# Role-conditioned adapter layers with attention and two MLP blocks over token sequences

A Trainium2 kernel in raw Bass, and a series of changes to it. Each change is traced through the code, then its result is given.

The kernel sorts 32 sequences by role into 10 chunks of four positions, runs adapter layer 0 per chunk, then attention and two MLPs over halves of 512 tokens (the second MLP takes its last half as two quarters of 256), then adapter layers 2 and 3 per chunk. `plan` makes one list of steps, and the tensor, scalar, vector and gpsimd engines each walk that list and run their own body for every step they know. The sync engine loads adapter weights into `WSLOTS` slots and MLP weight pieces into three `stage` buffers. The attention and MLP weights and their inputs are split into a high and a low half, and `split_matmul` adds three products per tile into one of eight PSUM banks. Counting semaphores order everything: a producer raises one per finished item, a consumer waits for the count it needs, and `take` keeps a bank until its last reader has raised its count.

## The inputs

The reference program's inputs, by name, type and shape:

~~~text
x: float32 [32, 32, 256]
itok_B_1_2: int32 [32]
itok_B_17_1546: int32 [32]
_lenS: int32 [32]
L0_cond_W_down: float32 [3, 256, 128]
L0_cond_b_down: float32 [3, 128]
L0_cond_W_up: float32 [3, 128, 256]
L0_cond_b_up: float32 [3, 256]
L0_cond_gamma: float32 [3, 256]
L0_cond_beta: float32 [3, 256]
L1_cond_Wq: float32 [256, 256]
L1_cond_Wk: float32 [256, 256]
L1_cond_Wv: float32 [256, 256]
L1_cond_Wp: float32 [256, 256]
L1_cond_bp: float32 [256]
L1_cond_cW1: float32 [256, 1024]
L1_cond_cb1: float32 [1024]
L1_cond_cW2: float32 [1024, 256]
L1_cond_cb2: float32 [256]
L1_cond_mW1: float32 [512, 1024]
L1_cond_mb1: float32 [1024]
L1_cond_mW2: float32 [1024, 256]
L1_cond_mb2: float32 [256]
L2_cond_W_down: float32 [3, 256, 128]
L2_cond_b_down: float32 [3, 128]
L2_cond_W_up: float32 [3, 128, 256]
L2_cond_b_up: float32 [3, 256]
L2_cond_gamma: float32 [3, 256]
L2_cond_beta: float32 [3, 256]
L3_cond_W_down: float32 [3, 256, 128]
L3_cond_b_down: float32 [3, 128]
L3_cond_W_up: float32 [3, 128, 256]
L3_cond_b_up: float32 [3, 256]
L3_cond_ln_w: float32 [3, 256]
L3_cond_ln_b: float32 [3, 256]
~~~

## The kernel

This version passes the check below. Parts that the changes do not touch are left out, as marked.

~~~python
from contextlib import ExitStack
import concourse.bass as bass
from concourse import mybir
F32 = mybir.dt.float32
F32R = mybir.dt.float32r
I32 = mybir.dt.int32
U32 = mybir.dt.uint32
ALU = mybir.AluOpType
ACT = mybir.ActivationFunctionType
X_AXIS = mybir.AxisListType.X
P = 128
B, S, D = 32, 32, 256
N = B * S
R = 3
KD = D // P
HID = 4 * D
JT = HID // P
HALF = N // 2
G = HALF // P
WB = P // S
CHUNKS = (B + R * (WB - 1)) // WB
POS = B + WB
LN_EPS = 1e-5
SCALE = float(D) ** -0.5
BD, GAMMA0, BETA0, GAMMA2, BETA2 = (0, 1, 2), 3, 5, 7, 9
PER_ROLE = 11
BP = PER_ROLE * R
CB1, CB2 = BP + KD, BP + KD + JT
MB1, MB2 = CB2 + KD, CB2 + KD + JT
ROWS = MB2 + KD
XSLOTS, YSLOTS, WSLOTS, TSLOTS = 3, 4, 4, 6
PROJECT_BANKS = 0, 4
PHASES = ((0, HALF), (HALF, HALF), (0, HALF), (HALF, HALF // 2), (HALF + HALF // 2, HALF // 2))
STAGE = 3
def plan():
    steps = [("order",), ("fold_transpose", 0), ("fold_transpose", 1), ("vectors",), ("fold", 0), ("fold_low", 0), ("load", 0, 0)]
    def ticks(stages, t, lo, hi):
        for name, late in stages:
            c = lo + t - late
            if lo <= c < hi:
                steps.append((name[:-1], int(name[-1]), c))
    first = (("up0", 1), ("center0", 2), ("down0", 0), ("turn0", 3), ("load0", -1))
    last_a = (("down2", 0), ("down3", 2), ("center2", 1))
    last_b = (("load2", -1), ("up2", 0), ("turn2", 1), ("up3", 2), ("finish3", 3))
    def tick0(t):
        ticks(first, t, 0, CHUNKS)
    for t in range(9):
        tick0(t)
    steps.extend([("split", 0), ("tokens", 0)])
    tick0(9)
    steps.extend([("project", 0)])
    tick0(10)
    steps.extend([("scores", 0)])
    tick0(11)
    steps.extend([("probs", 0), ("fold", 1)])
    tick0(12)
    steps.extend([("fold_low", 1), ("weights", 0), ("split", 1), ("mix", 0), ("tokens", 1), ("project", 1),
                  ("weights", 1), ("attend", 0), ("scores", 1), ("probs", 1), ("weights", 2), ("weights", 3)])
    steps.extend([("hidden", 0, j) for j in range(3)])
    steps.extend([("mix", 1)])
    steps.extend([("hidden", 0, j) for j in range(3, 5)])
    steps.extend([("attend", 1)])
    steps.extend([("hidden", 0, j) for j in range(5, 8)])
    steps.extend([("weights", 4), ("outer", 0, 0), ("weights", 5)])
    for j in range(JT):
        steps.append(("hidden", 1, j))
        if j in (1, 4):
            steps.append(("weights", 6 + (j == 4)))
    steps.extend([("outer", 1, 0), ("weights", 8)])
    for j in range(JT):
        steps.append(("hidden", 2, j))
        if j == 3:
            steps.append(("weights", 9))
    steps.extend([("outer", 2, 0)])
    starts = {0: 0, 1: 1, 2: 2, 3: 3, 4: 6, 5: 7, 6: 11, 7: 12, 8: 13, 9: 14}
    def half_tick(n):
        for name, late in (last_a, last_b)[n % 2]:
            for c, start in starts.items():
                if start == n // 2 - late:
                    steps.append((name[:-1], int(name[-1]), c))
    n = -1
    for phase in (3, 4):
        for unit in [("hidden", phase, j) for j in range(JT)] + [("outer", phase, q) for q in range(4)]:
            steps.append(unit)
            if unit != ("hidden", 3, 0):
                half_tick(n)
                n += 1
    while n < 2 * (starts[CHUNKS - 1] + 4):
        half_tick(n)
        n += 1
    return steps
def build(nc, a, out):
    steps = plan()
    with ExitStack() as ctx:
        at = [(nc.sbuf_base + 31) // 32 * 32]
        def place(name, shape, dt, offset=None):
            size = 4
            for n in shape[1:]:
                size *= n
            size = (size + 31) // 32 * 32
            if offset is None:
                offset = at[0]
                at[0] += size
            return nc.alloc_sbuf_tensor_at(name, shape, dt, offset=offset)
        def sem(name):
            return ctx.enter_context(nc.semaphore(name))
        bank = [ctx.enter_context(nc.psum_tensor(f"bank{b}", [P, 512], F32)) for b in range(8)]
# ... lines 108 to 236 left out
        vectors_ps = sem("vectors_ps")
        vectors_ready = sem("vectors_ready")
        chunk_vecs_ready = sem("chunk_vecs_ready")
        target_ready = sem("target_ready")
        wT_ps = sem("wT_ps")
        wT_ready = sem("wT_ready")
        fold_ps = sem("fold_ps")
        fold_high = sem("fold_high")
        fold_ready = sem("fold_ready")
        w_high = sem("w_high")
        w_ready = sem("w_ready")
        order_ready = sem("order_ready")
        sumA_ready = sem("sumA_ready")
        sumB_ready = sem("sumB_ready")
        dots_copied = sem("dots_copied")
        xT_ps = sem("xT_ps")
        resA_ready = sem("resA_ready")
        resB_ready = sem("resB_ready")
        xA_ready = sem("xA_ready")
        downA_ps = sem("downA_ps")
        hA_ready = sem("hA_ready")
        upA_ps = sem("upA_ps")
        varA_ready = sem("varA_ready")
        rstdA_ready = sem("rstdA_ready")
        normA_ready = sem("normA_ready")
        normA_T_ps = sem("normA_T_ps")
        x1_window = sem("x1_window")
        zB_ready = sem("zB_ready")
        downB_ps = sem("downB_ps")
        hB_ready = sem("hB_ready")
        upB_ps = sem("upB_ps")
# ... lines 268 to 294 left out
        def lane_a(layer, c):
            return c if layer == 0 else CHUNKS + c
        def chain_bank(layer, c):
            if layer == 0:
                return 4 + c % 3
            if layer == 2:
                return 4 + c % 2
            return 6 if c < 6 or c % 2 else 3
        def turn_bank(layer, c):
            return 7 if layer == 0 or c < 6 or c % 2 else 2
        def ring_bank(phase, j):
            return 2 + j % (3 if phase < 3 else 2)
        def first_final(c):
            return 1 + sum(WB * (c + 1) * S > tok for tok, _ in PHASES[3:])
        def half_of(phase):
            lo, width = PHASES[phase]
            return lo // HALF, slice(lo % HALF, lo % HALF + width)
        def rows(w, t):
            return a[w][t * P:(t + 1) * P, :]
        def four_tiles(w, t):
            return a[w][t * 4 * P:(t + 1) * 4 * P, :].rearrange("(k p) n -> p k n", p=P)
        def wide(slot):
            return stage[slot][:, :]
        def tiled(slot):
            return stage[slot][:, :].rearrange("p (k n) -> p k n", n=D)
        pieces = []
# ... lines 321 to 328 left out
        def filling(p):
            return (p + 2) % STAGE, (p + 2) // STAGE + 1
# ... lines 331 to 334 left out
        def _(sp):
# ... lines 336 to 338 left out
            for n, pair in enumerate((("L1_cond_Wq", "L1_cond_Wk"), ("L1_cond_Wv", "L1_cond_Wp"))):
                for m, w in enumerate(pair):
                    sp.dma_start(tiled(n)[:, KD * m:KD * (m + 1), :],
                                 a[w].rearrange("(k p) n -> p k n", p=P)).then_inc(stage_in[n], 16)
            def piece(p):
                slot, _ = filling(p)
                src, view, _ = pieces[p]
                if p == 1:
                    sp.wait_ge(wT_ps, 2)
                elif p == 2:
                    sp.wait_ge(fold_ps, KD)
                elif p > 2:
                    sp.wait_ge(w_ready, p - STAGE + 1)
                sp.dma_start(view(slot), src).then_inc(stage_in[slot], 16)
            role = []
            def adapter_weights(layer, c):
                if layer == 3:
                    slot, down, up, done = c % WSLOTS, wdB, wuB, wB_in
                    if c >= WSLOTS:
                        sp.wait_ge(upB_ps, c - WSLOTS + 1)
                else:
                    i = lane_a(layer, c)
                    slot, down, up, done = i % WSLOTS, wdA, wuA, wA_in
                    if i >= WSLOTS:
                        sp.wait_ge(upA_ps, i - WSLOTS + 1)
                r = role[c]
                sp.dma_start(down[slot][:, :, :],
                             a[down_w[layer]].rearrange("r (k p) n -> r p k n", p=P)[bass.ds(r, 1), :, :, :]
                             .rearrange("r p k n -> (r p) k n")).then_inc(done[slot], 16)
                sp.dma_start(up[slot][:, :],
                             a[up_w[layer]][bass.ds(r, 1), :, :].rearrange("r p n -> (r p) n")).then_inc(done[slot], 16)
            sp.wait_ge(constants, 1)
            for n, w in enumerate(("L0_cond_b_up", "L2_cond_b_up", "L3_cond_b_up")):
                sp.dma_start(bu_rows[32 * n:32 * n + R, :], a[w]).then_inc(bu_in, 16)
            sp.wait_ge(chunks_ready, 1)
            for c in range(CHUNKS):
                role.append(sp.value_load(chunk_role_i[0:1, c:c + 1], min_val=0, max_val=R - 1))
                adapter_weights(0, c)
                if c in (1, 4):
                    piece((1, 4).index(c))
            for name, w in (("gamma3", "L3_cond_ln_w"), ("beta3", "L3_cond_ln_b")):
                sp.dma_start(table[name][:, :, :], a[w].partition_broadcast(P)).then_inc(tables_in, 16)
            piece(2)
            piece(3)
            for c in range(WSLOTS):
                adapter_weights(2, c)
                adapter_weights(3, c)
            for p in range(4, len(pieces)):
                piece(p)
            for c in range(WSLOTS, CHUNKS):
                adapter_weights(2, c)
                adapter_weights(3, c)
        @block.tensor
        def _(pe):
            read = [None] * 8
            def take(b, done, value):
                if read[b]:
                    pe.wait_ge(*read[b])
                read[b] = (done, value)
            def split_matmul(dst, w, x, first, last):
                pe.matmul(dst, w[0], x[0], start=first, stop=False)
                pe.matmul(dst, w[0], x[1], start=False, stop=False)
                return pe.matmul(dst, w[1], x[0], start=False, stop=last)
            def vectors():
                pe.wait_ge(constants, 1)
                pe.wait_ge(vectors_in, 7 * 16)
                pe.wait_ge(mlp_vectors_in, 5 * 16)
                take(0, vectors_ready, 1)
                pe.transpose(bank[0][:, 0:ROWS], vec_rows[:, :], ident[0:ROWS, 0:ROWS]).then_inc(vectors_ps, 1)
            def find_order():
                pe.wait_ge(sorts_ready, 1)
                pe.wait_ge(spread_ready, 1)
                take(1, order_ready, 1)
                for n in range(2):
                    mm = pe.matmul(bank[1][:, n * POS:(n + 1) * POS], spread[:, n, :], sorts[:, :],
                                   start=True, stop=True)
                mm.then_inc(order_ps, 1)
            def fold_transpose(part):
                pe.wait_ge(constants, 1)
                for n, (slot, half) in ((0, (0, 0)), (1, (0, 1))) if part == 0 else ((2, (1, 0)),):
                    pe.wait_ge(stage_in[slot], 32)
                    take(2 + n, wT_ready, n + 1)
                    for i in range(KD):
# ... lines 422 to 424 left out
                    tr.then_inc(wT_ps, 1)
            def fold(n):
                left, right = (("q", "k"), ("v", None))[n]
                take(2 * n + 1, fold_ready, n + 1)
# ... lines 429 to 434 left out
                mm.then_inc(fold_ps, 1)
            def load(layer, c):
                if layer:
                    return
# ... lines 439 to 464 left out
            def up(layer, c):
                dst = bank[chain_bank(layer, c)][:, 0:D]
                if layer == 3:
                    pe.wait_ge(resB_ready, c + 1)
                    h, w, done = hB[c % XSLOTS], wuB[c % WSLOTS], upB_ps
                else:
                    i = lane_a(layer, c)
                    pe.wait_ge(hA_ready if layer == 0 else resA_ready, c + 1)
                    h, w, done = hA[i % XSLOTS], wuA[i % WSLOTS], upA_ps
                if c == 0 and layer == 0:
                    pe.wait_ge(bu_ready, 1)
                    pe.wait_ge(hot_ready, 1)
                lo = 32 * (0, 2, 3).index(layer)
                pe.matmul(dst, hot[lo:lo + R, c, :], bu[0][lo:lo + R, :], start=True, stop=False)
                pe.matmul(dst, hot[lo:lo + R, c, :], bu[1][lo:lo + R, :], start=False, stop=False)
                pe.matmul(dst, h[:, :], w[:, :], start=False, stop=True).then_inc(done, 1)
# ... lines 481 to 487 left out
            def windows_done(h):
                pe.wait_ge(x1_window, KD * (6 if h == 0 else CHUNKS))
            def tokens(h):
                windows_done(h)
                for q in range(2):
# ... lines 493 to 498 left out
                    tr.then_inc(tokens_ps, 1)
            def pair(base, w, x, done, read_by, h):
                for m in range(KD):
                    take(base + m, read_by, KD * h + m + 1)
                    for k in range(KD):
                        mm = split_matmul(bank[base + m][:, :], [v[:, k, m * P:(m + 1) * P] for v in w],
                                          [v[:, k, :] for v in x], k == 0, k == KD - 1)
                    mm.then_inc(done, 1)
            def project(h):
                pe.wait_ge(fold_ready, 1)
                pe.wait_ge(x1_split, h + 1)
                pair(PROJECT_BANKS[h], wqk, x1, project_ps, y_ready, h)
            def scores(h):
                pe.wait_ge(y_ready, KD * (h + 1))
                take(2, dots_copied, h + 1)
# ... lines 514 to 518 left out
                mm.then_inc(scores_ps, 1)
            def mix(h):
                pe.wait_ge(tokens_ready, 2 * (h + 1))
                pe.wait_ge(probs_ready, h + 1)
                for m in range(KD):
# ... lines 524 to 527 left out
                    mm.then_inc(mix_ps, 1)
            def attend(h):
                pe.wait_ge(fold_ready, 2)
                pe.wait_ge(z_ready, KD * (h + 1))
                pair(0, wvp, z, attend_ps, ao_ready, h)
            def hidden(phase, j):
                (h, cols), n = half_of(phase), phase * JT + j
                b = ring_bank(phase, j)
                take(b, g_high, n + 1)
                if phase < 2:
                    pe.wait_ge(w_ready, KD)
                    pe.wait_ge(ao_ready, KD * (h + 1))
                    w, x = cw1, [(ao[h], k) for k in range(KD)]
                else:
                    pe.wait_ge(w_ready, 8)
                    pe.wait_ge(cms_ready, KD * (h + 1))
                    w, x = mw1, [(ao[h], k) for k in range(KD)] + [(cms[h], k) for k in range(KD)]
                for k, (v, kk) in enumerate(x):
                    mm = split_matmul(bank[b][:, 0:PHASES[phase][1]], [u[:, k, j * P:(j + 1) * P] for u in w],
                                      [u[:, kk, cols] for u in v], k == 0, k == len(x) - 1)
                mm.then_inc(hidden_ps, 1)
            def outer(phase, part):
                w = cw2 if phase < 2 else mw2
                if part == 0:
                    for m in range(KD):
                        if phase < 2:
                            take(m, cms_full_ready, KD * phase + m + 1)
                        else:
                            take(m, x2_ready, KD * (phase - 2) + m + 1)
                    pe.wait_ge(w_ready, 4 if phase < 2 else 10)
                tiles = range(JT) if phase < 3 else range(2 * part, 2 * part + 2)
                width = PHASES[phase][1]
                for k in tiles:
                    pe.wait_ge(g_ready, phase * JT + k + 1)
                    for m in range(KD):
                        mm = split_matmul(bank[m][:, 0:width], [v[:, k, m * P:(m + 1) * P] for v in w],
                                          [v[:, k, 0:width] for v in g], k == 0, k == JT - 1)
                        if k == JT - 1:
                            mm.then_inc(outer_ps, 1)
            do = {"vectors": vectors, "order": find_order, "fold_transpose": fold_transpose, "fold": fold,
                  "load": load, "down": down, "up": up, "turn": turn, "tokens": tokens, "project": project, "scores": scores, "mix": mix, "attend": attend,
                  "hidden": hidden, "outer": outer}
            for name, *args in steps:
                if name in do:
                    do[name](*args)
        @block.scalar
        def _(act):
# ... lines 575 to 585 left out
            first_tok = []
            def vectors():
                act.wait_ge(hot_col_ready, 1)
                act.copy(hot[:, :, :], hot_col[:, :].unsqueeze(2).to_broadcast([P, CHUNKS, P])).then_inc(hot_ready, 1)
                act.wait_ge(chunks_ready, 1)
                act.wait_ge(vectors_ps, 1)
                act.copy(vecs[:, :], bank[0][:, 0:ROWS]).then_inc(vectors_ready, 1)
            def fold_transpose(part):
                for n, w in ((0, "q"), (1, "k")) if part == 0 else ((2, "v"),):
                    act.wait_ge(wT_ps, n + 1)
                    act.copy(wT[w][:, :, :].rearrange("p t n -> p (t n)"), bank[2 + n][:, :]).then_inc(wT_ready, 1)
            def fold(n):
                act.wait_ge(fold_ps, n + 1)
                act.copy((wqk, wvp)[n][0][:, :, :].rearrange("p k n -> p (k n)"), bank[2 * n + 1][:, :]).then_inc(fold_high, 1)
            def load(layer, c):
                if layer:
                    return
                act.wait_ge(xT_ps, c + 1)
                if c >= XSLOTS:
                    act.wait_ge(downA_ps, c - XSLOTS + 1)
                act.copy(xA[c % XSLOTS][:, :, :].rearrange("p k n -> p (k n)"),
                         bank[chain_bank(0, c)][:, 0:D]).then_inc(xA_ready, 1)
                first_tok.append(act.value_load(start_tok_i[0:1, c:c + 1], min_val=0, max_val=N))
            def down(layer, c):
                src = bank[chain_bank(layer, c)][:, D:D + P]
                if layer == 3:
                    act.wait_ge(downB_ps, c + 1)
                    if c >= XSLOTS:
                        act.wait_ge(upB_ps, c - XSLOTS + 1)
                    if c >= YSLOTS:
                        act.wait_ge(out_done[c % YSLOTS], 16 * (c // YSLOTS))
# ... lines 617 to 661 left out
            def project(h):
                if h:
                    act.wait_ge(scores_ps, h)
                for m in range(KD):
                    act.wait_ge(project_ps, KD * h + m + 1)
                    act.copy(y_T[:, m, :], bank[PROJECT_BANKS[h] + m][:, :]).then_inc(y_ready, 1)
            def scores(h):
                act.wait_ge(dots_ready, h + 1)
                act.activation(weighed[:, :, :].rearrange("p g n -> p (g n)"),
                               dots[:, :, :].rearrange("p g n -> p (g n)"), ACT.Exp, scale=SCALE).then_inc(exp_ready, 1)
# ... lines 672 to 677 left out
            def attend(h):
                for m in range(KD):
                    act.wait_ge(attend_ps, KD * h + m + 1)
                    act.activation(ao[h][0][:, m, :], bank[m][:, :], ACT.Identity,
                                   bias=vecs[:, BP + m:BP + m + 1]).then_inc(ao_high, 1)
# ... lines 683 to 709 left out
        def _(dve):
            own = [0]
            def link(ins):
                own[0] += 1
                ins.then_inc(dve_own, 1)
                dve.wait_ge(dve_own, own[0])
            def find_windows():
                dve.wait_ge(constants, 2)
                link(dve.tensor_scalar(past[:, :], seq_from[:, :], part_col[:, 0:1], None, ALU.is_le))
                link(dve.tensor_reduce(seq_col[:, :], past[:, :], X_AXIS, ALU.add))
                dve.scalar_tensor_tensor(out=tok_col[:, :], in0=seq_col[:, :], scalar=-float(S), in1=part_col[:, :],
                                         op0=ALU.mult, op1=ALU.add)
                dve.tensor_scalar(tok_spare[:, :], seq_col[:, :], -float(S), -float(N), ALU.mult, ALU.add)
                dve.wait_ge(ids_in, 48)
                link(dve.tensor_scalar(roles[:, :], roles_i[:, :], 0.0, float(R - 1), ALU.max, ALU.min))
                link(dve.tensor_scalar(key_col[:, 0:1], role_col_i[:, 0:1], 0.0, float(R - 1), ALU.max, ALU.min))
                link(dve.tensor_scalar(key_col[:, 0:1], key_col[:, 0:1], float(B), part_col[0:B, :], ALU.mult, ALU.add))
                link(dve.scalar_tensor_tensor(out=keys[:, :], in0=roles[:, :], scalar=float(B),
                                              in1=pos_row[:, 0:B], op0=ALU.mult, op1=ALU.add))
                link(dve.tensor_scalar(below[:, :], keys[0:B, :], key_col[:, 0:1], None, ALU.is_lt))
                link(dve.tensor_reduce(pos_col[:, :], below[:, :], X_AXIS, ALU.add))
                dve.tensor_scalar(sorts[:, :], pos_row[0:B, :], pos_col[:, 0:1], None,
                                  ALU.is_equal).then_inc(sorts_ready, 1)
                link(dve.tensor_tensor(is_role[:, :, :], roles[:, :].unsqueeze(1).to_broadcast([P, R, B]),
                                       role_row[:, :, :], ALU.is_equal))
                link(dve.tensor_reduce(count[:, :], is_role[:, :, :], X_AXIS, ALU.add))
                link(dve.tensor_tensor(more[:, :, :], count[:, :].unsqueeze(2).to_broadcast([P, R, 8]),
                                       four_row[:, :, :], ALU.is_gt))
                link(dve.tensor_reduce(wins[:, :], more[:, :, :], X_AXIS, ALU.add))
                dve.tensor_scalar(ends4[:, 0:1], wins[:, 0:1], float(WB), None, ALU.mult)
                dve.scalar_tensor_tensor(out=short[:, :], in0=wins[:, 0:2], scalar=-float(WB),
                                         in1=count[:, 0:2], op0=ALU.mult, op1=ALU.add)
                link(dve.tensor_scalar(ends4[:, 1:2], wins[:, 1:2], wins[:, 0:1], float(WB), ALU.add, ALU.mult))
                link(dve.tensor_tensor(later[:, :, :], chunk4_row[:, :].unsqueeze(1).to_broadcast([P, 2, CHUNKS]),
                                       ends4[:, :].unsqueeze(2).to_broadcast([P, 2, CHUNKS]), ALU.is_ge))
                link(dve.tensor_tensor(chunk_role[:, :], later[:, 0, :], later[:, 1, :], ALU.add))
                dve.tensor_copy(chunk_role_i[:, :], chunk_role[:, :])
                dve.tensor_scalar(hot_col[:, :], chunk_role[:, :], tok_col[:, 0:1], None,
                                  ALU.is_equal).then_inc(hot_col_ready, 1)
                link(dve.scalar_tensor_tensor(out=start[:, :], in0=later[:, 0, :], scalar=short[:, 0:1],
                                              in1=chunk4_row[:, :], op0=ALU.mult, op1=ALU.add))
                link(dve.scalar_tensor_tensor(out=start[:, :], in0=later[:, 1, :], scalar=short[:, 1:2],
                                              in1=start[:, :], op0=ALU.mult, op1=ALU.add))
                link(dve.tensor_scalar(start[:, :], start[:, :], float(B), None, ALU.min))
                dve.tensor_scalar(start_tok_i[:, :], start[:, :], float(S), None, ALU.mult).then_inc(chunks_ready, 1)
                link(dve.tensor_tensor(reach[:, :, :], pos_row[:, :].unsqueeze(1).to_broadcast([P, CHUNKS, POS]),
                                       start[:, :].unsqueeze(2).to_broadcast([P, CHUNKS, POS]), ALU.subtract))
            def find_order():
                dve.wait_ge(order_ps, 1)
                link(dve.scalar_tensor_tensor(out=reach[:, :, :], in0=reach[:, :, :], scalar=seq_col[:, 0:1],
                                              in1=bank[1][:, 0:POS].unsqueeze(1).to_broadcast([P, CHUNKS, POS]),
                                              op0=ALU.is_equal, op1=ALU.mult))
                link(dve.tensor_reduce(seq_at[:, :], reach[:, :, :], X_AXIS, ALU.add))
                dve.tensor_scalar(from_row_i[:, :], seq_at[:, :], float(S), tok_col[:, 0:1],
                                  ALU.mult, ALU.add).then_inc(rows_in_ready, 1)
                dve.tensor_copy(codes[:, :], bank[1][:, POS:2 * POS]).then_inc(order_ready, 1)
                link(dve.tensor_scalar(end[:, :], later[:, 0, :], count[:, 1:2], count[:, 0:1], ALU.mult, ALU.add))
                link(dve.scalar_tensor_tensor(out=end[:, :], in0=later[:, 1, :], scalar=count[:, 2:3],
                                              in1=end[:, :], op0=ALU.mult, op1=ALU.add))
                dve.scalar_tensor_tensor(out=valid[:, :], in0=start[:, :], scalar=seq_col[:, 0:1], in1=end[:, :],
                                         op0=ALU.add, op1=ALU.is_lt)
                link(dve.tensor_scalar(row_at[:, :], seq_at[:, :], float(S), tok_spare[:, 0:1], ALU.mult, ALU.add))
                link(dve.tensor_tensor(row_at[:, :], row_at[:, :], valid[:, :], ALU.mult))
                dve.tensor_scalar(row_at_i[:, :], row_at[:, :], spare_col[:, 0:1], None, ALU.add).then_inc(rows_ready, 1)
            def vectors():
                dve.wait_ge(bu_in, 48)
                dve.tensor_copy(bu[0][0:2 * 32 + R, :], bu_rows[0:2 * 32 + R, :]).then_inc(bu_high, 1)
                dve.wait_ge(bu_high, 1)
                dve.tensor_tensor(bu[1][0:2 * 32 + R, :], bu_rows[0:2 * 32 + R, :],
                                  bu[0][0:2 * 32 + R, :].bitcast(F32), ALU.subtract).then_inc(bu_ready, 1)
                dve.wait_ge(vectors_ready, 1)
                link(dve.tensor_tensor(role_hot[:, :, :], chunk_role[:, :].unsqueeze(2).to_broadcast([P, CHUNKS, R]),
                                       role_in[:, :, :], ALU.is_equal))
                for v in range(PER_ROLE):
                    mine = (vecs[:, R * v:R * (v + 1)] if v in BD else
                            vecs[:, R * GAMMA0:BP].rearrange("p (v r m) -> p v m r", r=R, m=KD)
                            [:, (v - GAMMA0) // KD, (v - GAMMA0) % KD, :])
                    ins = dve.tensor_tensor(picked[:, v, :, :], role_hot[:, :, :],
                                            mine.unsqueeze(1).to_broadcast([P, CHUNKS, R]), ALU.mult)
                link(ins)
                dve.tensor_reduce(chunk_vecs[:, :, :], picked[:, :, :, :], X_AXIS, ALU.add).then_inc(chunk_vecs_ready, 1)
                for m in range(KD):
                    ins = dve.tensor_scalar(target[:, m, :], codes[:, :], (part_col, part_col2)[m][:, 0:1],
                                            vecs[:, CB2 + m:CB2 + m + 1], ALU.is_equal, ALU.add)
                ins.then_inc(target_ready, 1)
            def fold(n):
                dve.wait_ge(fold_high, n + 1)
                w = (wqk, wvp)[n]
                dve.tensor_tensor(w[1][:, :, :].rearrange("p k n -> p (k n)"), bank[2 * n + 1][:, :],
                                  w[0][:, :, :].rearrange("p k n -> p (k n)").bitcast(F32),
                                  ALU.subtract).then_inc(fold_ready, 1)
            def weights(p):
                slot, fill = filling(p)
                _, view, parts = pieces[p]
                if p == 4:
                    dve.wait_ge(attend_ps, 2 * KD)
                if p == 8:
                    dve.wait_ge(hidden_ps, 2 * JT)
                dve.wait_ge(stage_in[slot], 16 * fill + (16 if slot < 2 else 0))
                dve.tensor_copy(parts[0], view(slot)).then_inc(w_high, 1)
            def moments(y, x, st, mv, k, bank_ap, done, summed, n):
                dve.tensor_tensor(y, bank_ap, x, ALU.add).then_inc(summed, 1)
                dve.wait_ge(summed, n + 1)
                link(dve.bn_stats(st[:, k, :], y))
                dve.bn_aggr(mv[:, k, :], st[:, k, :]).then_inc(done, 1)
            first_tok, role = [], []
            def load(layer, c):
                if layer == 0:
                    return
                i = lane_a(2, c)
                dve.wait_ge(x2_ready, KD * first_final(c))
                dve.wait_ge(downA_ps, i - XSLOTS + 1)
                dve.tensor_scalar(xA[i % XSLOTS][:, :, :], x1T[:, :, bass.ds(first_tok[c], P)], 0.0, 1.0,
                                  ALU.max, ALU.min).then_inc(xA_ready, 1)
            def up(layer, c):
                if layer == 3:
                    k = c % YSLOTS
                    y = yB[k][:, :]
                    dve.wait_ge(upB_ps, c + 1)
                    moments(y, y, statsB, mvB, k, bank[chain_bank(3, c)][:, 0:D], varB_ready, sumB_ready, c)
                else:
                    i = lane_a(layer, c)
                    k = i % YSLOTS
                    y = yA[k][:, :]
                    if layer == 0 and c >= YSLOTS:
                        dve.wait_ge(normA_T_ps, c - YSLOTS + 1)
                    dve.wait_ge(upA_ps, i + 1)
                    moments(y, x_tok[c % TSLOTS][:, :] if layer == 0 else y, statsA, mvA, k,
                            bank[chain_bank(layer, c)][:, 0:D], varA_ready, sumA_ready, i)
            def center(layer, c):
# ... lines 840 to 842 left out
                dve.tensor_scalar(yA[k][:, :], yA[k][:, :], mvA[:, k, 0:1], rstdA[:, k, 1:2],
                                  ALU.subtract, ALU.mult).then_inc(normA_ready, 1)
            def finish(layer, c):
                k = c % YSLOTS
# ... lines 847 to 853 left out
                dve.scalar_tensor_tensor(out=yB[k][:, :], in0=yB[k][:, :], scalar=rstdB[:, k, 1:2],
                                         in1=table["beta3"][:, bass.ds(r, 1), :].rearrange("p r n -> p (r n)"),
                                         op0=ALU.mult, op1=ALU.add).then_inc(out_ready, 1)
            def split(h):
                dve.wait_ge(x1_window, KD * (6 if h == 0 else CHUNKS))
                if h:
                    dve.wait_ge(project_ps, KD * h)
                src = x1T[:, :, h * HALF:(h + 1) * HALF]
                link(dve.tensor_copy(x1[0][:, :, :], src))
                dve.tensor_tensor(x1[1][:, :, :], src, x1[0][:, :, :].bitcast(F32), ALU.subtract).then_inc(x1_split, 1)
            def scores(h):
                dve.wait_ge(scores_ps, h + 1)
                for q in range(WB):
# ... lines 867 to 872 left out
                dve.tensor_tensor(dots[:, :, :], dots[:, :, :], peak[:, :].unsqueeze(2).to_broadcast([P, G, S]),
                                  ALU.subtract).then_inc(dots_ready, 1)
            def soften(h):
                dve.wait_ge(exp_ready, h + 1)
# ... lines 877 to 887 left out
                ins.then_inc(probs_ready, 1)
            def mix(h):
                for m in range(KD):
                    dve.wait_ge(z_high, KD * h + m + 1)
                    dve.tensor_tensor(z[1][:, m, :], bank[m][:, :], z[0][:, m, :].bitcast(F32),
                                      ALU.subtract).then_inc(z_ready, 1)
            def attend(h):
                for m in range(KD):
                    dve.wait_ge(ao_high, KD * h + m + 1)
                    dve.scalar_tensor_tensor(out=ao[h][1][:, m, :], in0=bank[m][:, :],
                                             scalar=vecs[:, BP + m:BP + m + 1], in1=ao[h][0][:, m, :].bitcast(F32),
                                             op0=ALU.add, op1=ALU.subtract).then_inc(ao_ready, 1)
            def hidden(phase, j):
                n, width = phase * JT + j, PHASES[phase][1]
                dve.wait_ge(g_high, n + 1)
                dve.tensor_tensor(g[1][:, j, 0:width], g_full[n % 2][:, 0:width], g[0][:, j, 0:width].bitcast(F32),
                                  ALU.subtract).then_inc(g_ready, 1)
                if n < CHUNKS:
                    first_tok.append(dve.value_load(start_tok_i[0:1, n:n + 1], min_val=0, max_val=N))
                elif n < 2 * CHUNKS:
                    role.append(dve.value_load(chunk_role_i[0:1, n - CHUNKS:n - CHUNKS + 1], min_val=0, max_val=R - 1))
            def outer(phase, part):
# ... lines 910 to 912 left out
                if phase < 2:
# ... lines 914 to 917 left out
                    for m in range(KD):
                        dve.wait_ge(outer_ps, KD * phase + m + 1)
                        dve.tensor_tensor(cms_full[:, m, :].rearrange("p (b s) -> p b s", s=S),
                                          bank[m][:, :].rearrange("p (b s) -> p b s", s=S),
                                          target[:, m, h * (B // 2):(h + 1) * (B // 2)].unsqueeze(2).to_broadcast([P, B // 2, S]),
                                          ALU.add).then_inc(cms_full_ready, 1)
                    for m in range(KD):
                        dve.wait_ge(cms_high, KD * phase + m + 1)
                        dve.tensor_tensor(cms[h][1][:, m, :], cms_full[:, m, :], cms[h][0][:, m, :].bitcast(F32),
                                          ALU.subtract).then_inc(cms_ready, 1)
                else:
                    lo, width = PHASES[phase]
                    dve.wait_ge(sum_ready, KD * (lo // HALF + 1))
                    for m in range(KD):
                        dve.wait_ge(outer_ps, KD * phase + m + 1)
                        part = x1T[:, m, lo:lo + width]
                        dve.scalar_tensor_tensor(out=part, in0=bank[m][:, 0:width],
                                                 scalar=vecs[:, MB2 + m:MB2 + m + 1], in1=part,
                                                 op0=ALU.add, op1=ALU.add).then_inc(x2_ready, 1)
            find_windows()
            do = {"vectors": lambda: None, "order": lambda: (find_order(), vectors()), "fold_low": fold,
                  "weights": weights, "load": load, "up": up, "center": center, "finish": finish,
                  "split": split, "scores": scores, "probs": soften, "mix": mix, "attend": attend,
                  "hidden": hidden, "outer": outer}
            for name, *args in steps:
                if name in do:
                    do[name](*args)
        @block.gpsimd
        def _(pool):
            own = [0]
            def link(ins):
                own[0] += 1
                ins.then_inc(pool_own, 1)
                pool.wait_ge(pool_own, own[0])
            link(pool.memset(ident[:, :], 0.0))
            link(pool.memset(bu_rows[:, :], 0.0))
            pool.affine_select(out=ident[:, :], in_=ident[:, :], compare_op=ALU.not_equal, fill=1.0, base=0,
                               pattern=[[-1, P]], channel_multiplier=1).then_inc(constants, 1)
            def iota(dst, pattern, base=0, mult=0):
                return pool.iota(dst, pattern, base=base, channel_multiplier=mult,
                                 allow_small_or_imprecise_dtypes=True)
            iota(pos_row[:, :], [[1, POS]])
            iota(part_col[:, :], [[0, 1]], 0, 1)
            iota(role_row[:, :, :], [[1, R], [0, B]])
            iota(four_row[:, :, :], [[0, R], [WB, 8]])
            iota(chunk4_row[:, :], [[WB, CHUNKS]])
            iota(role_in[:, :, :], [[0, CHUNKS], [1, R]])
            iota(part_col2[:, :], [[0, 1]], P, 1)
            iota(spare_col[:, :], [[0, 1]], N, 1)
            pool.memset(power[:, :], -0.5)
            iota(seq_from[:, :], [[S, WB - 1]], S, 0).then_inc(constants, 1)
            for row, w, n in ((BP, "L1_cond_bp", KD), (CB1, "L1_cond_cb1", JT), (CB2, "L1_cond_cb2", KD),
                              (MB1, "L1_cond_mb1", JT), (MB2, "L1_cond_mb2", KD)):
                pool.dma_start(vec_rows[row:row + n, :], a[w].rearrange("(n p) -> n p", p=P)).then_inc(mlp_vectors_in, 16)
            pool.memset(x1T[:, :, N:POS * S], 0.0)
            pool.memset(probs_T[:, :, :], 0.0).then_inc(constants, 1)
            def weights(p):
                slot, _ = filling(p)
                _, view, parts = pieces[p]
                pool.wait_ge(w_high, p + 1)
                pool.tensor_tensor(parts[1], view(slot), parts[0].bitcast(F32), ALU.subtract).then_inc(w_ready, 1)
            def gather(c):
                if c >= TSLOTS:
                    pool.wait_ge(sumA_ready, c - TSLOTS + 1)
                pool.indirect_dma_start(
                    out=x_tok[c % TSLOTS][:, :], out_offset=None, in_=a["x"].rearrange("b s d -> (b s) d"),
                    in_offset=bass.IndirectOffsetOnAxis(ap=from_row_i[:, c:c + 1], axis=0)
                    ).then_inc(x_in[c % TSLOTS], 16)
            def find_order():
                pool.wait_ge(rows_in_ready, 1)
                for c in range(TSLOTS):
                    gather(c)
            def rstd(var, mv, k, ready, n, done):
                pool.wait_ge(ready, n)
                link(pool.tensor_scalar(var[:, k, 0:1], mv[:, k, 1:2], LN_EPS, None, ALU.add))
                pool.tensor_tensor(var[:, k, 1:2], var[:, k, 0:1], power[:, :], ALU.pow).then_inc(done, 1)
            def up(layer, c):
                if layer == 3:
                    rstd(rstdB, mvB, c % YSLOTS, varB_ready, c + 1, rstdB_ready)
                else:
                    i = lane_a(layer, c)
                    rstd(rstdA, mvA, i % YSLOTS, varA_ready, i + 1, rstdA_ready)
                if layer == 0 and c + TSLOTS < CHUNKS:
                    gather(c + TSLOTS)
            def finish(layer, c):
                if c == 0:
                    pool.wait_ge(rows_ready, 1)
                pool.wait_ge(out_ready, c + 1)
                pool.indirect_dma_start(
                    out=out.rearrange("b s d -> (b s) d"),
                    out_offset=bass.IndirectOffsetOnAxis(ap=row_at_i[:, c:c + 1], axis=0),
                    in_=yB[c % YSLOTS][:, :], in_offset=None,
                    bounds_check=N - 1, oob_is_err=False).then_inc(out_done[c % YSLOTS], 16)
            def outer(phase, part):
                if phase < 2:
                    for m in range(KD):
                        pool.wait_ge(cms_full_ready, KD * phase + m + 1)
                        half = x1T[:, m, phase * HALF:(phase + 1) * HALF]
                        pool.tensor_tensor(half, half, cms_full[:, m, :], ALU.add).then_inc(sum_ready, 1)
            do = {"order": find_order, "weights": weights, "up": up, "finish": finish, "outer": outer}
            for name, *args in steps:
                if name in do:
                    do[name](*args)
            for k in range(YSLOTS):
                pool.wait_ge(out_done[k], 16 * len(range(k, CHUNKS, YSLOTS)))
def kernel(**inputs):
    import numpy as np
# ... lines 1025 to 1028 left out
    for name, value in inputs.items():
# ... lines 1030 to 1033 left out
        aps[name] = nc.dram_tensor(f"in_{name}", v.shape, mybir.dt.from_np(v.dtype), kind="ExternalInput").ap()
    out = nc.dram_tensor("out", (B, S, D), F32, kind="ExternalOutput").ap()
# ... lines 1036 to 1038 left out
~~~

## The check

Each version is built for the chip and then run in the instruction-level simulator with its race detector on. The run must end, and the outputs must be finite and agree with the reference within bounds. A version can fail by a data race (a PSUM bank conflict among them), a semaphore race, a deadlock, NaN or inf, wrong values, a read of memory that it has not written, or a refusal by the build. The simulator fills memory that was never written with NaN and refuses most reads of bytes that still belong to an earlier tile.

## Change 1, to the kernel above

~~~diff
--- before.py
+++ after.py
@@ -31,31 +31,32 @@
 XSLOTS, YSLOTS, WSLOTS, TSLOTS = 3, 4, 4, 6
 PROJECT_BANKS = 0, 4
 PHASES = ((0, HALF), (HALF, HALF), (0, HALF), (HALF, HALF // 2), (HALF + HALF // 2, HALF // 2))
+DVE_PIECES = 2
 STAGE = 3
 def plan():
-    steps = [("order",), ("fold_transpose", 0), ("fold_transpose", 1), ("vectors",), ("fold", 0), ("fold_low", 0), ("load", 0, 0)]
+    steps = [("order",), ("fold_transpose", 0), ("fold_transpose", 1), ("vectors",), ("fold", 0), ("load", 0, 0)]
     def ticks(stages, t, lo, hi):
         for name, late in stages:
             c = lo + t - late
             if lo <= c < hi:
                 steps.append((name[:-1], int(name[-1]), c))
-    first = (("up0", 1), ("center0", 2), ("down0", 0), ("turn0", 3), ("load0", -1))
-    last_a = (("down2", 0), ("down3", 2), ("center2", 1))
-    last_b = (("load2", -1), ("up2", 0), ("turn2", 1), ("up3", 2), ("finish3", 3))
+    first = (("center0", 2), ("up0", 1), ("down0", 0), ("turn0", 2), ("load0", -1))
+    last_a = (("down2", 0), ("down3", 2), ("center2", 1), ("finish3", 3))
+    last_b = (("load2", -1), ("turn2", 1), ("up2", 0), ("up3", 2))
     def tick0(t):
         ticks(first, t, 0, CHUNKS)
-    for t in range(9):
+    for t in range(8):
         tick0(t)
-    steps.extend([("split", 0), ("tokens", 0)])
+    steps.extend([("split", 0), ("tokens", 0), ("project", 0), ("weights", 0)])
+    tick0(8)
     tick0(9)
-    steps.extend([("project", 0)])
+    steps.extend([("weights", 1), ("scores", 0)])
     tick0(10)
-    steps.extend([("scores", 0)])
+    steps.extend([("fold", 1)])
+    steps.extend([("probs", 0)])
     tick0(11)
-    steps.extend([("probs", 0), ("fold", 1)])
-    tick0(12)
-    steps.extend([("fold_low", 1), ("weights", 0), ("split", 1), ("mix", 0), ("tokens", 1), ("project", 1),
-                  ("weights", 1), ("attend", 0), ("scores", 1), ("probs", 1), ("weights", 2), ("weights", 3)])
+    steps.extend([("split", 1), ("mix", 0), ("tokens", 1), ("project", 1), ("attend", 0), ("scores", 1),
+                  ("probs", 1), ("weights", 2), ("weights", 3)])
     steps.extend([("hidden", 0, j) for j in range(3)])
     steps.extend([("mix", 1)])
     steps.extend([("hidden", 0, j) for j in range(3, 5)])
@@ -807,6 +808,9 @@
                     dve.wait_ge(hidden_ps, 2 * JT)
                 dve.wait_ge(stage_in[slot], 16 * fill + (16 if slot < 2 else 0))
                 dve.tensor_copy(parts[0], view(slot)).then_inc(w_high, 1)
+                if p < DVE_PIECES:
+                    dve.wait_ge(w_high, p + 1)
+                    dve.tensor_tensor(parts[1], view(slot), parts[0].bitcast(F32), ALU.subtract).then_inc(w_ready, 1)
             def moments(y, x, st, mv, k, bank_ap, done, summed, n):
                 dve.tensor_tensor(y, bank_ap, x, ALU.add).then_inc(summed, 1)
                 dve.wait_ge(summed, n + 1)
@@ -935,7 +939,7 @@
                                                  scalar=vecs[:, MB2 + m:MB2 + m + 1], in1=part,
                                                  op0=ALU.add, op1=ALU.add).then_inc(x2_ready, 1)
             find_windows()
-            do = {"vectors": lambda: None, "order": lambda: (find_order(), vectors()), "fold_low": fold,
+            do = {"vectors": lambda: None, "order": lambda: (find_order(), vectors()), "fold": fold,
                   "weights": weights, "load": load, "up": up, "center": center, "finish": finish,
                   "split": split, "scores": scores, "probs": soften, "mix": mix, "attend": attend,
                   "hidden": hidden, "outer": outer}
@@ -972,8 +976,12 @@
             pool.memset(x1T[:, :, N:POS * S], 0.0)
             pool.memset(probs_T[:, :, :], 0.0).then_inc(constants, 1)
             def weights(p):
+                if p < DVE_PIECES:
+                    return
                 slot, _ = filling(p)
                 _, view, parts = pieces[p]
+                if p == DVE_PIECES:
+                    pool.wait_ge(w_ready, p)
                 pool.wait_ge(w_high, p + 1)
                 pool.tensor_tensor(parts[1], view(slot), parts[0].bitcast(F32), ALU.subtract).then_inc(w_ready, 1)
             def gather(c):
~~~

The change reorders the steps in `plan`, runs the vector engine's `fold` at the "fold" step, and gives the low halves of the first `DVE_PIECES` weight pieces to the vector engine. Two things are to be checked: whether six `turn` windows are in `x1T` before `split(0)` and `tokens(0)` need them, and whether `w_ready` counts the pieces in order across both engines.

`("turn0", 2)` gives chunk `t - 2`, so `for t in range(8)` places the `turn` steps of chunks 0 to 5 ahead of `("split", 0)` and `("tokens", 0)`. Each stands behind its own `center`, which heads the same tick, and its `up` of the tick before. `split(0)` and `windows_done(0)` wait for `x1_window` at `KD * 6` = 12, the count of six windows, so no later step is needed. `short` is at least -3 for each of two role changes; chunk 6 therefore starts at position 24 - 6 = 18 or above, column 576, and six windows cover the 512 columns that are read.

On the vector engine `weights(0)` and `weights(1)` subtract behind `dve.wait_ge(w_high, p + 1)` and bring `w_ready` to 1 and 2. Gpsimd returns for those pieces and at `p == DVE_PIECES` waits for 2 before its own increments, 3 to 10. Count p + 1 thus means pieces 0 to p, as `piece`, `hidden` and `outer` assume. The moved `fold` brings `fold_ready` to 1 before `project(0)` and 2 before `attend(0)`.

Verdict: it passes the check.

Result: the version passed the check.

## Change 2, on top of change 1

~~~diff
--- before.py
+++ after.py
@@ -73,22 +73,21 @@
         if j == 3:
             steps.append(("weights", 9))
     steps.extend([("outer", 2, 0)])
-    starts = {0: 0, 1: 1, 2: 2, 3: 3, 4: 6, 5: 7, 6: 11, 7: 12, 8: 13, 9: 14}
-    def half_tick(n):
-        for name, late in (last_a, last_b)[n % 2]:
-            for c, start in starts.items():
-                if start == n // 2 - late:
-                    steps.append((name[:-1], int(name[-1]), c))
-    n = -1
-    for phase in (3, 4):
-        for unit in [("hidden", phase, j) for j in range(JT)] + [("outer", phase, q) for q in range(4)]:
+    def with_chain(phase, lo, hi):
+        units = [("hidden", phase, j) for j in range(JT)] + [("outer", phase, q) for q in range(4)]
+        halves = 2 * (hi - lo + 3)
+        done = 0
+        steps.extend(units[:2] + [("load", 2, lo)])
+        for n, unit in enumerate(units[2:]):
             steps.append(unit)
-            if unit != ("hidden", 3, 0):
-                half_tick(n)
-                n += 1
-    while n < 2 * (starts[CHUNKS - 1] + 4):
-        half_tick(n)
-        n += 1
+            while done * (len(units) - 2) < (n + 1) * halves:
+                ticks((last_a, last_b)[done % 2], done // 2, lo, hi)
+                done += 1
+    with_chain(3, 0, 4)
+    with_chain(4, 4, 6)
+    steps.append(("load", 2, 6))
+    for t in range(CHUNKS - 6 + 3):
+        ticks(last_a + last_b, t, 6, CHUNKS)
     return steps
 def build(nc, a, out):
     steps = plan()
@@ -250,6 +249,7 @@
         sumA_ready = sem("sumA_ready")
         sumB_ready = sem("sumB_ready")
         dots_copied = sem("dots_copied")
+        x2_sum = sem("x2_sum")
         xT_ps = sem("xT_ps")
         resA_ready = sem("resA_ready")
         resB_ready = sem("resB_ready")
~~~

The change replaces the `starts` table and `half_tick` with `with_chain`, which interleaves the last layers' chunks with phases 3 and 4, and declares a semaphore `x2_sum`. Two things are to be checked: whether each `load(2, c)` follows the `outer` step that brings `x2_ready` to `KD * first_final(c)`, and whether every stage of all `CHUNKS` chunks is issued once, in an order all engines can complete.

`first_final(c)` compares 128 * (c + 1) with 512 and 768: it is 1 for chunks 0 to 3, 2 for 4 and 5, 3 for 6 to 9. `load` therefore waits for `x2_ready` at 2, 4 or 6, and each of phases 2, 3 and 4 adds `KD` = 2. `("outer", 2, 0)` precedes `with_chain(3, 0, 4)`; all of phase 3 precedes `load(2, 4)`; all of phase 4 precedes `load(2, 6)`. The vector engine's own earlier steps supply each count.

`halves` is 14 for four chunks and 10 for two, and the `while` over ten units ends with `done` equal to it, so ticks 0 to 6 and 0 to 4 are all issued. The largest lag is 3, so the last `finish3` falls on the last tick; `range(CHUNKS - 6 + 3)` is 7 ticks for chunks 6 to 9. Per chunk the order is load, down2, up2, center2, turn2, down3, up3, finish3. On SP, `adapter_weights(2, 9)` stands behind `adapter_weights(3, 8)`, which needs `upB_ps` 5, given by `up3` of chunk 4 inside `with_chain(4, 4, 6)`. `x2_sum` has no wait.

Verdict: it passes the check.

Result: the version passed the check.

## Change 3, on top of change 2

~~~diff
--- before.py
+++ after.py
@@ -47,12 +47,13 @@
         ticks(first, t, 0, CHUNKS)
     for t in range(8):
         tick0(t)
+        if t == 1:
+            steps.append(("fold", 1))
     steps.extend([("split", 0), ("tokens", 0), ("project", 0), ("weights", 0)])
     tick0(8)
     tick0(9)
     steps.extend([("weights", 1), ("scores", 0)])
     tick0(10)
-    steps.extend([("fold", 1)])
     steps.extend([("probs", 0)])
     tick0(11)
     steps.extend([("split", 1), ("mix", 0), ("tokens", 1), ("project", 1), ("attend", 0), ("scores", 1),
@@ -375,12 +376,10 @@
             for c in range(CHUNKS):
                 role.append(sp.value_load(chunk_role_i[0:1, c:c + 1], min_val=0, max_val=R - 1))
                 adapter_weights(0, c)
-                if c in (1, 4):
-                    piece((1, 4).index(c))
+                if c in (1, 4, 6, 8):
+                    piece((1, 4, 6, 8).index(c))
             for name, w in (("gamma3", "L3_cond_ln_w"), ("beta3", "L3_cond_ln_b")):
                 sp.dma_start(table[name][:, :, :], a[w].partition_broadcast(P)).then_inc(tables_in, 16)
-            piece(2)
-            piece(3)
             for c in range(WSLOTS):
                 adapter_weights(2, c)
                 adapter_weights(3, c)
@@ -554,7 +553,7 @@
                         if phase < 2:
                             take(m, cms_full_ready, KD * phase + m + 1)
                         else:
-                            take(m, x2_ready, KD * (phase - 2) + m + 1)
+                            take(m, x2_sum, KD * (phase - 2) + m + 1)
                     pe.wait_ge(w_ready, 4 if phase < 2 else 10)
                 tiles = range(JT) if phase < 3 else range(2 * part, 2 * part + 2)
                 width = PHASES[phase][1]
@@ -808,9 +807,6 @@
                     dve.wait_ge(hidden_ps, 2 * JT)
                 dve.wait_ge(stage_in[slot], 16 * fill + (16 if slot < 2 else 0))
                 dve.tensor_copy(parts[0], view(slot)).then_inc(w_high, 1)
-                if p < DVE_PIECES:
-                    dve.wait_ge(w_high, p + 1)
-                    dve.tensor_tensor(parts[1], view(slot), parts[0].bitcast(F32), ALU.subtract).then_inc(w_ready, 1)
             def moments(y, x, st, mv, k, bank_ap, done, summed, n):
                 dve.tensor_tensor(y, bank_ap, x, ALU.add).then_inc(summed, 1)
                 dve.wait_ge(summed, n + 1)
@@ -823,8 +819,7 @@
                 i = lane_a(2, c)
                 dve.wait_ge(x2_ready, KD * first_final(c))
                 dve.wait_ge(downA_ps, i - XSLOTS + 1)
-                dve.tensor_scalar(xA[i % XSLOTS][:, :, :], x1T[:, :, bass.ds(first_tok[c], P)], 0.0, 1.0,
-                                  ALU.max, ALU.min).then_inc(xA_ready, 1)
+                dve.tensor_copy(xA[i % XSLOTS][:, :, :], x1T[:, :, bass.ds(first_tok[c], P)]).then_inc(xA_ready, 1)
             def up(layer, c):
                 if layer == 3:
                     k = c % YSLOTS
@@ -937,7 +932,9 @@
                         part = x1T[:, m, lo:lo + width]
                         dve.scalar_tensor_tensor(out=part, in0=bank[m][:, 0:width],
                                                  scalar=vecs[:, MB2 + m:MB2 + m + 1], in1=part,
-                                                 op0=ALU.add, op1=ALU.add).then_inc(x2_ready, 1)
+                                                 op0=ALU.add, op1=ALU.add).then_inc(x2_sum, 1)
+                        dve.wait_ge(x2_sum, KD * (phase - 2) + m + 1)
+                        dve.tensor_scalar(part, part, 0.0, 1.0, ALU.max, ALU.min).then_inc(x2_ready, 1)
             find_windows()
             do = {"vectors": lambda: None, "order": lambda: (find_order(), vectors()), "fold": fold,
                   "weights": weights, "load": load, "up": up, "center": center, "finish": finish,
~~~

The change moves `("fold", 1)` and two `piece` calls earlier, removes the vector engine's subtraction from `weights`, and clamps `x1T` in `outer`, with `x2_sum` marking the sum. Two things are to be checked: whether `x2_sum` and `x2_ready` cover the bank reads and the clamped `x1T` respectively, and whether `parts[1]` is written and `w_ready` raised once for every piece.

In `outer` the `scalar_tensor_tensor` reads `bank[m]` and raises `x2_sum`; PE's `take(m, x2_sum, KD * (phase - 2) + m + 1)` keeps the bank for that count. The clamp waits for the same count, rewrites `part` and raises `x2_ready`, for which `load` waits. This place holds.

The vector engine's `weights` now ends with `w_high`. Gpsimd's `weights` returns for pieces 0 and 1, and for piece 2 waits for `w_ready` 2 before its first increment. Low halves 0 and 1 stay unwritten and `w_ready` stays 0.

SP reaches `piece(3)` behind `adapter_weights(0, 8)` and waits for `w_ready` 1; `adapter_weights(0, 9)` is queued behind it. Chunk 9 uses slot 1, filled for chunks 1, 5 and 9 with 32 each: `wA_in[1]` stands at 64 of 96, so PE stays in `down(0, 9)`. The vector engine waits in `scores(0)` for `scores_ps` 1, which PE raises later. Gpsimd waits in `up(0, 9)` for `varA_ready` 10, which the vector engine raises after `scores(0)`. Gpsimd's `weights(2)` lies behind that, so SP, gpsimd, vector engine and PE wait in a circle.

Verdict: it deadlocks.

Result: the version deadlocked.

~~~text
DeadlockException: Deadlock detected!
simulate(): machine quiescent with 14 timeline(s) still parked — deadlock:
  Core 0: PE waits for SP, SP waits for PL, PL waits for DVE, DVE waits for PE.
  Core 0: PE is stuck at I-653 (EventSemaphore, just before kernel.py:463): wA_in1 (Sem108) is 64 and must be >= 96. SP I-375 (DMACopy, kernel.py:367) would add 16, but comes 5 instructions after I-360, where SP is stuck; 5 more instructions would add to it.
  Core 0: SP is stuck at I-360 (DMACopy, kernel.py:354): w_ready (Sem149) is 0 and must be >= 1. PL I-3495 (TensorTensor, kernel.p
~~~

## Change 4, to the kernel above

~~~diff
--- before.py
+++ after.py
@@ -31,9 +31,10 @@
 XSLOTS, YSLOTS, WSLOTS, TSLOTS = 3, 4, 4, 6
 PROJECT_BANKS = 0, 4
 PHASES = ((0, HALF), (HALF, HALF), (0, HALF), (HALF, HALF // 2), (HALF + HALF // 2, HALF // 2))
+DVE_PIECES = 2
 STAGE = 3
 def plan():
-    steps = [("order",), ("fold_transpose", 0), ("fold_transpose", 1), ("vectors",), ("fold", 0), ("fold_low", 0), ("load", 0, 0)]
+    steps = [("order",), ("fold_transpose", 0), ("fold_transpose", 1), ("vectors",), ("fold", 0), ("load", 0, 0)]
     def ticks(stages, t, lo, hi):
         for name, late in stages:
             c = lo + t - late
@@ -935,7 +936,7 @@
                                                  scalar=vecs[:, MB2 + m:MB2 + m + 1], in1=part,
                                                  op0=ALU.add, op1=ALU.add).then_inc(x2_ready, 1)
             find_windows()
-            do = {"vectors": lambda: None, "order": lambda: (find_order(), vectors()), "fold_low": fold,
+            do = {"vectors": lambda: None, "order": lambda: (find_order(), vectors()), "fold": fold,
                   "weights": weights, "load": load, "up": up, "center": center, "finish": finish,
                   "split": split, "scores": scores, "probs": soften, "mix": mix, "attend": attend,
                   "hidden": hidden, "outer": outer}
@@ -972,8 +973,12 @@
             pool.memset(x1T[:, :, N:POS * S], 0.0)
             pool.memset(probs_T[:, :, :], 0.0).then_inc(constants, 1)
             def weights(p):
+                if p < DVE_PIECES:
+                    return
                 slot, _ = filling(p)
                 _, view, parts = pieces[p]
+                if p == DVE_PIECES:
+                    pool.wait_ge(w_ready, p)
                 pool.wait_ge(w_high, p + 1)
                 pool.tensor_tensor(parts[1], view(slot), parts[0].bitcast(F32), ALU.subtract).then_inc(w_ready, 1)
             def gather(c):
~~~

The change runs the vector engine's `fold` at the "fold" step, and makes gpsimd's `weights` return for pieces below `DVE_PIECES` and wait on `w_ready` at that piece. Two things are to be checked: whether `fold_ready` still reaches each count that `project` and `attend` wait for, and whether `w_ready` reaches each count that `piece`, `hidden`, `outer` and gpsimd's `weights` wait for.

The list keeps `("fold", 0)` and `("fold", 1)`, and the vector engine's table now has `fold` under that name; the remaining `("fold_low", 1)` has no entry there. `fold(0)` waits for `fold_high` 1 and raises `fold_ready` to 1 before `project(0)` needs it. `fold(1)`, behind `probs(0)`, waits for `fold_high` 2 and raises `fold_ready` to 2 before `attend(0)`. This place holds.

The vector engine's `weights(p)` ends with `tensor_copy` and `then_inc(w_high, 1)`. Gpsimd's `weights(0)` and `weights(1)` return, so `w_ready` is 0 when gpsimd comes to `weights(2)`. There `pool.wait_ge(w_ready, p)` asks for 2, and the subtraction that would add the first 1 is the instruction behind that wait. Gpsimd waits for itself.

The others follow. SP stands in `piece(3)`, whose wait is `w_ready` at 3 - 3 + 1 = 1. The vector engine gets through `weights(2)` and stops in `weights(3)`, where `stage_in[2]` must be 32 and holds 16 from piece 0. PE stops in `hidden(0, 0)` at `pe.wait_ge(w_ready, KD)`, a count of 2. Each needs, directly or through SP, an increment that gpsimd cannot issue.

Verdict: it deadlocks.

Result: the version deadlocked.

~~~text
DeadlockException: Deadlock detected!
simulate(): machine quiescent with 11 timeline(s) still parked — deadlock:
  Core 0: PL waits for an instruction of its own.
  Core 0: PL is stuck at I-3482 (EventSemaphore, just before kernel.py:983): w_ready (Sem149) is 0 and must be >= 2. PL I-3483 (TensorTensor, kernel.py:983) would add 1, but comes 1 instruction after this wait, on the same engine; 7 more instructions would add to it.
  Core 0: PE is stuck at I-749 (EventSemaphore, just before kernel.py:400): w_ready (Sem149) is 0 and must be >= 2. PL I-3483 (TensorTensor, kernel.py:983) would add 1, but comes 1 instruction after I-3482, where PL is stuck; 7 more instructions would add to it.
[cut]
~~~

## Change 5, on top of change 2

~~~diff
--- before.py
+++ after.py
@@ -47,12 +47,13 @@
         ticks(first, t, 0, CHUNKS)
     for t in range(8):
         tick0(t)
+        if t == 1:
+            steps.append(("fold", 1))
     steps.extend([("split", 0), ("tokens", 0), ("project", 0), ("weights", 0)])
     tick0(8)
     tick0(9)
     steps.extend([("weights", 1), ("scores", 0)])
     tick0(10)
-    steps.extend([("fold", 1)])
     steps.extend([("probs", 0)])
     tick0(11)
     steps.extend([("split", 1), ("mix", 0), ("tokens", 1), ("project", 1), ("attend", 0), ("scores", 1),
@@ -554,7 +555,7 @@
                         if phase < 2:
                             take(m, cms_full_ready, KD * phase + m + 1)
                         else:
-                            take(m, x2_ready, KD * (phase - 2) + m + 1)
+                            take(m, x2_sum, KD * (phase - 2) + m + 1)
                     pe.wait_ge(w_ready, 4 if phase < 2 else 10)
                 tiles = range(JT) if phase < 3 else range(2 * part, 2 * part + 2)
                 width = PHASES[phase][1]
@@ -823,8 +824,7 @@
                 i = lane_a(2, c)
                 dve.wait_ge(x2_ready, KD * first_final(c))
                 dve.wait_ge(downA_ps, i - XSLOTS + 1)
-                dve.tensor_scalar(xA[i % XSLOTS][:, :, :], x1T[:, :, bass.ds(first_tok[c], P)], 0.0, 1.0,
-                                  ALU.max, ALU.min).then_inc(xA_ready, 1)
+                dve.tensor_copy(xA[i % XSLOTS][:, :, :], x1T[:, :, bass.ds(first_tok[c], P)]).then_inc(xA_ready, 1)
             def up(layer, c):
                 if layer == 3:
                     k = c % YSLOTS
@@ -937,7 +937,9 @@
                         part = x1T[:, m, lo:lo + width]
                         dve.scalar_tensor_tensor(out=part, in0=bank[m][:, 0:width],
                                                  scalar=vecs[:, MB2 + m:MB2 + m + 1], in1=part,
-                                                 op0=ALU.add, op1=ALU.add).then_inc(x2_ready, 1)
+                                                 op0=ALU.add, op1=ALU.add).then_inc(x2_sum, 1)
+                        dve.wait_ge(x2_sum, KD * (phase - 2) + m + 1)
+                        dve.tensor_scalar(part, part, 0.0, 1.0, ALU.max, ALU.min).then_inc(x2_ready, 1)
             find_windows()
             do = {"vectors": lambda: None, "order": lambda: (find_order(), vectors()), "fold": fold,
                   "weights": weights, "load": load, "up": up, "center": center, "finish": finish,
~~~

The change moves `("fold", 1)` to just after the second tick, and moves the clamp of `x1T` from `load` to `outer`, where `x2_sum` marks the sum and `x2_ready` the clamp. Two things are to be checked: whether the tensor engine may reuse `bank[m]` once `x2_sum` reaches its count, and whether each `load` copies only columns of `x1T` that are clamped or zero.

In `outer` the vector engine's `scalar_tensor_tensor` reads `bank[m]` and raises `x2_sum`; the clamp behind it touches only `part` of `x1T`. PE's `take` in phases 2, 3 and 4 records `x2_sum` counts 1 and 2, 3 and 4, 5 and 6, and phase 3 waits for 1 and 2 before it writes banks 0 and 1 again. The count belongs to the instruction that reads the bank, so reuse is safe. The clamp reads what that instruction wrote, and `dve.wait_ge(x2_sum, ...)` stands between, as the Trainium skill page "VectorE: DVE Perf Modes" requires for a same-engine read after write.

`load` waits for `x2_ready`, raised by the clamp, at 2 for chunks 0 to 3, 4 for 4 and 5, 6 above. A window ends by column 128 * (c + 1): 512, then 768, so each column below 1024 is clamped. Columns from 1024 up start as gpsimd's zeros and belong to positions 32 and above; `end` is at most 32, so `valid` is 0 there, and `bounds_check=N - 1` drops those rows.

`fold(1)` remains a single step, so `piece(2)` still follows its matmuls.

Verdict: it passes the check.

Result: the version passed the check.

## Change 6, on top of change 2

~~~diff
--- before.py
+++ after.py
@@ -47,12 +47,13 @@
         ticks(first, t, 0, CHUNKS)
     for t in range(8):
         tick0(t)
+        if t == 1:
+            steps.append(("fold", 1))
     steps.extend([("split", 0), ("tokens", 0), ("project", 0), ("weights", 0)])
     tick0(8)
     tick0(9)
     steps.extend([("weights", 1), ("scores", 0)])
     tick0(10)
-    steps.extend([("fold", 1)])
     steps.extend([("probs", 0)])
     tick0(11)
     steps.extend([("split", 1), ("mix", 0), ("tokens", 1), ("project", 1), ("attend", 0), ("scores", 1),
@@ -375,12 +376,10 @@
             for c in range(CHUNKS):
                 role.append(sp.value_load(chunk_role_i[0:1, c:c + 1], min_val=0, max_val=R - 1))
                 adapter_weights(0, c)
-                if c in (1, 4):
-                    piece((1, 4).index(c))
+                if c in (1, 4, 6, 8):
+                    piece((1, 4, 6, 8).index(c))
             for name, w in (("gamma3", "L3_cond_ln_w"), ("beta3", "L3_cond_ln_b")):
                 sp.dma_start(table[name][:, :, :], a[w].partition_broadcast(P)).then_inc(tables_in, 16)
-            piece(2)
-            piece(3)
             for c in range(WSLOTS):
                 adapter_weights(2, c)
                 adapter_weights(3, c)
@@ -554,7 +553,7 @@
                         if phase < 2:
                             take(m, cms_full_ready, KD * phase + m + 1)
                         else:
-                            take(m, x2_ready, KD * (phase - 2) + m + 1)
+                            take(m, x2_sum, KD * (phase - 2) + m + 1)
                     pe.wait_ge(w_ready, 4 if phase < 2 else 10)
                 tiles = range(JT) if phase < 3 else range(2 * part, 2 * part + 2)
                 width = PHASES[phase][1]
@@ -823,8 +822,7 @@
                 i = lane_a(2, c)
                 dve.wait_ge(x2_ready, KD * first_final(c))
                 dve.wait_ge(downA_ps, i - XSLOTS + 1)
-                dve.tensor_scalar(xA[i % XSLOTS][:, :, :], x1T[:, :, bass.ds(first_tok[c], P)], 0.0, 1.0,
-                                  ALU.max, ALU.min).then_inc(xA_ready, 1)
+                dve.tensor_copy(xA[i % XSLOTS][:, :, :], x1T[:, :, bass.ds(first_tok[c], P)]).then_inc(xA_ready, 1)
             def up(layer, c):
                 if layer == 3:
                     k = c % YSLOTS
@@ -937,7 +935,9 @@
                         part = x1T[:, m, lo:lo + width]
                         dve.scalar_tensor_tensor(out=part, in0=bank[m][:, 0:width],
                                                  scalar=vecs[:, MB2 + m:MB2 + m + 1], in1=part,
-                                                 op0=ALU.add, op1=ALU.add).then_inc(x2_ready, 1)
+                                                 op0=ALU.add, op1=ALU.add).then_inc(x2_sum, 1)
+                        dve.wait_ge(x2_sum, KD * (phase - 2) + m + 1)
+                        dve.tensor_scalar(part, part, 0.0, 1.0, ALU.max, ALU.min).then_inc(x2_ready, 1)
             find_windows()
             do = {"vectors": lambda: None, "order": lambda: (find_order(), vectors()), "fold": fold,
                   "weights": weights, "load": load, "up": up, "center": center, "finish": finish,
~~~

The change moves `("fold", 1)` and the calls `piece(2)` and `piece(3)` earlier, and moves the clamp of `x1T` from `load` to `outer`, with `x2_sum` marking the sum. Two things are to be checked: whether the sync engine's waits on `fold_ps` and `w_ready` can be met before the remaining `adapter_weights(0, c)` are issued, and whether `x2_ready` follows the clamp of every column `load` copies.

`piece(2)` stands behind `adapter_weights(0, 6)` and waits for `fold_ps` 2. `fold(1)` now follows `tick0(1)`, and through that tick PE uses the adapter weights of chunks 0 and 1 only, which are issued already. The slot it refills, `stage[1]`, has no later fold. `piece(3)` stands behind `adapter_weights(0, 8)` and waits for `w_ready` 1, which the vector engine's `weights(0)` gives ahead of `tick0(8)`. That step needs `stage_in[2]` 16 from `piece(0)`, and `split(0)` before it needs six windows; ticks up to 7 use the adapter weights of chunks 0 to 7, all issued. `adapter_weights(0, 9)` is then free before `down(0, 9)` in `tick0(9)`. The low-half subtraction that raises `w_ready` is also the last read of `stage[2]`.

In `outer` the sum raises `x2_sum`, the clamp waits for that count and raises `x2_ready`. `load` waits for 2, 4 or 6, for windows ending by column 512, by 768, or beyond; phases 2, 3 and 4 clamp 0 to 512, 512 to 768 and 768 to 1024. Columns from 1024 up hold positions 32 and above, whose `valid` is 0, so `bounds_check=N - 1` discards them.

Verdict: it passes the check.

Result: the version passed the check.

## Change 7, to the kernel above

~~~diff
--- before.py
+++ after.py
@@ -819,8 +819,7 @@
                 i = lane_a(2, c)
                 dve.wait_ge(x2_ready, KD * first_final(c))
                 dve.wait_ge(downA_ps, i - XSLOTS + 1)
-                dve.tensor_scalar(xA[i % XSLOTS][:, :, :], x1T[:, :, bass.ds(first_tok[c], P)], 0.0, 1.0,
-                                  ALU.max, ALU.min).then_inc(xA_ready, 1)
+                dve.tensor_copy(xA[i % XSLOTS][:, :, :], x1T[:, :, bass.ds(first_tok[c], P)]).then_inc(xA_ready, 1)
             def up(layer, c):
                 if layer == 3:
                     k = c % YSLOTS
~~~

The change replaces the `tensor_scalar` in the vector engine's `load`, which applied a maximum with 0.0 and a minimum with 1.0, by a `tensor_copy` of the same `x1T` window into `xA`. Two things are to be checked: whether the window of `x1T` already lies between 0.0 and 1.0 when `load` reads it, and whether `xA_ready` still follows the complete write of `xA`.

The write to `x1T` that `load` waits for is in the vector engine's `outer`. Its `scalar_tensor_tensor`, with `op0=ALU.add, op1=ALU.add`, sums `bank[m]`, a bias column of `vecs` and the old `x1T`, and this instruction itself raises `x2_ready`. `load` waits for `KD * first_final(c)` of these, 2, 4 or 6, and then reads the sum as it stands. Nothing in an addition keeps it between 0.0 and 1.0, and the normalised rows behind `x1T` come from `center`, which subtracts the mean and so yields both signs. The replaced `tensor_scalar` applied `ALU.max` with 0.0 and `ALU.min` with 1.0 during this read; `tensor_copy` applies neither. Negative elements and elements above 1.0 can now enter `xA` in any of the ten chunks.

`xA_ready` is attached to the copy as it was to the clamp, for the same slot `i % XSLOTS` and behind the same `downA_ps` wait at `i - XSLOTS + 1`, so it follows the whole write. Ordering is intact; layer 2 simply takes a different input, and layer 3 and the output inherit the difference, which is far larger than rounding.

Verdict: it gives wrong values.

Result: the version gave wrong values.

~~~text
output 0 (32, 32, 256): relative error 5.401e-01 (under 2e-2 is asked for); farthest at (14, 1, 15): -6.498013496398926 for -0.7563204765319824
~~~
